# A change to a kernel

A Trainium2 kernel in Tile for eight cores. Each change is traced through the code before it is run; then its result is given, and at the end why.

## The inputs

From the reference program:

~~~python
kernel_name = 'mk_macaron_d2_jaxref_r8_6a3c23'
~~~

The reference program's inputs, by name, type and shape, before any split over the cores:

~~~text
L0_attn_hidden_states: bfloat16 [1, 1024, 512]
L0_attn_Wq: bfloat16 [512, 4096]
L0_attn_bq: bfloat16 [4096]
L0_attn_Wk: bfloat16 [512, 4096]
L0_attn_bk: bfloat16 [4096]
L0_attn_Wv: bfloat16 [512, 4096]
L0_attn_bv: bfloat16 [4096]
L0_attn_Wo: bfloat16 [4096, 512]
L0_attn_bo: bfloat16 [512]
L0_attn_gq: bfloat16 [4096]
L0_attn_gk: bfloat16 [4096]
L0_ffn_w12: bfloat16 [1024, 512]
L0_ffn_b12: bfloat16 [1024]
L0_ffn_w3: bfloat16 [512, 512]
L0_ffn_b3: bfloat16 [512]
L1_attn_Wq: bfloat16 [4096, 512]
L1_attn_bq: bfloat16 [4096]
L1_attn_Wk: bfloat16 [1024, 512]
L1_attn_bk: bfloat16 [1024]
L1_attn_Wv: bfloat16 [1024, 512]
L1_attn_bv: bfloat16 [1024]
L1_attn_Wo: bfloat16 [512, 4096]
L1_attn_M: bfloat16 [8, 128, 128]
L1_attn_z: bfloat16 [8, 128]
L1_ffn_w_gate: bfloat16 [1376, 512]
L1_ffn_w_up: bfloat16 [1376, 512]
L1_ffn_w_down: bfloat16 [512, 1376]
~~~

## The kernel

This version passes the check below.

~~~python
from contextlib import ExitStack
import concourse.bass as bass
from concourse import mybir
from concourse.masks import make_identity
BF = mybir.dt.bfloat16
F32 = mybir.dt.float32
I8 = mybir.dt.int8
AF = mybir.ActivationFunctionType
OP = mybir.AluOpType
AX = mybir.AxisListType
GROUPS = [list(range(8))]
NUDGE = 1.0 + 2.0**-22
HALF = 0.5 - 2.0**-16
SCALE = 128.0**-0.5
GOOD = 128 * 32 * 8
def input_shard_spec():
    c = ("core_a", "core_b", "hbm")
    return {
        "L0_attn_hidden_states": (None, c, None),
        "L0_attn_Wq": (None, c),
        "L0_attn_Wk": (None, c),
        "L0_attn_Wv": (None, c),
        "L0_attn_bq": (c,),
        "L0_attn_bk": (c,),
        "L0_attn_bv": (c,),
        "L0_attn_gq": (c,),
        "L0_attn_gk": (c,),
        "L0_attn_Wo": (c, None),
        "L1_attn_Wo": (None, c),
        "L1_attn_M": (c, None, None),
    }
class K:
    def __init__(self, tc, ins, outs, pools):
        self.tc, self.nc, self.ins, self.outs = tc, tc.nc, ins, outs
        self.const, self.work, self.ps = pools
        self.n = 0
    def one(self, shape, dt=BF, name=None, tag=None, bufs=1):
        self.n += 1
        name = name or f"c{self.n}"
        return self.const.tile(shape, dt, name=name, tag=tag or name, bufs=bufs)
    def stage(self, shape, name):
        return self.const.tile(shape, BF, name=name, tag="stage", bufs=4)
    def xr(self, dt=F32):
        return self.const.tile([128, 512], dt, name="xr", tag="xr", bufs=3)
    def psb(self, shape=(128, 512), dt=F32):
        return self.ps.tile(list(shape), dt, name="pb", tag="pb", bufs=4)
    def psa(self, shape=(128, 1024), dt=F32):
        return self.ps.tile(list(shape), dt, name="pa", tag="pa", bufs=2)
    def evac(self, eng, out, in_):
        if eng == "v":
            self.nc.vector.tensor_copy(out, in_)
        else:
            self.nc.scalar.copy(out, in_)
    def load(self):
        nc, ins = self.nc, self.ins
        self.x0 = self.one([128, 512], BF, "x0")
        nc.sync.dma_start(self.x0[:], ins["L0_attn_hidden_states"][0])
        w12 = self.one([128, 8, 512], BF, "w12n", "A")
        v = ins["L0_ffn_w12"].rearrange("(m p) i -> p m i", p=128)
        nc.scalar.dma_start(w12[:, 0:4], v[:, 0:4])
        nc.sync.dma_start(w12[:, 4:8], v[:, 4:8])
        self.ident = self.one([128, 128], BF, "ident")
        make_identity(nc, self.ident[:])
        self.mhalf = self.one([128, 1], F32, "mhalf")
        nc.vector.memset(self.mhalf[:], -0.5)
        self.ones = self.one([128, 512], BF, "ones")
        nc.vector.memset(self.ones[:], 1.0)
        self.b12 = self.one([128, 1024], BF, "b12r")
        nc.vector.memset(self.b12[:], 0.0)
        nc.scalar.dma_start(self.b12[0:1, :], ins["L0_ffn_b12"][:].unsqueeze(0))
        self.bq1 = self.one([128, 8, 128], BF, "bq1r")
        nc.vector.memset(self.bq1[:], 0.0)
        w3 = self.stage([128, 4, 512], "w3n")
        nc.sync.dma_start(w3[:], ins["L0_ffn_w3"].rearrange("(m p) i -> p m i", p=128))
        self.b3 = self.one([128, 512], BF, "b3b")
        nc.scalar.dma_start(self.b3[:], ins["L0_ffn_b3"][:].unsqueeze(0).to_broadcast([128, 512]))
        self.W = {}
        self.raw = dict(w12=w12, w3=w3)
        gate = ins["L1_ffn_w_gate"]
        up = ins["L1_ffn_w_up"]
        def big(src, tile):
            nc.sync.dma_start(tile[:], src.rearrange("(m p) i -> p m i", p=128))
        def tail(src, tile):
            nc.sync.dma_start(tile[:, 0:2], src[1024:1280].rearrange("(m p) i -> p m i", p=128))
            nc.sync.dma_start(tile[0:96, 2], src[1280:1376])
        def wload(i, nm):
            nc.sync.dma_start(wqkv[:, i], ins["L0_attn_" + nm].rearrange("(k p) n -> p k n", p=128))
            self.W[nm] = wqkv[:, i]
        g01 = self.work.tile([128, 8, 512], BF, name="g01", tag="P")
        big(gate[0:1024], g01)
        u01 = self.work.tile([128, 8, 512], BF, name="u01", tag="P")
        big(up[0:1024], u01)
        wqkv = self.one([128, 3, 4, 512], BF, "wqkv", "wqkv")
        wload(0, "Wq")
        g2 = self.stage([128, 3, 512], "g2")
        tail(gate, g2)
        wload(1, "Wk")
        u2 = self.stage([128, 3, 512], "u2")
        tail(up, u2)
        rows = self.one([28, 128], BF, "rows")
        r = 0
        self.col = {}
        for nm, key, cnt in (("bq", "L0_attn_bq", 4), ("bk", "L0_attn_bk", 4),
                             ("bv", "L0_attn_bv", 4), ("gq", "L0_attn_gq", 4), ("gk", "L0_attn_gk", 4)):
            nc.sync.dma_start(rows[r:r + cnt], ins[key].rearrange("(h d) -> h d", d=128))
            self.col[nm] = r
            r += cnt
        nc.sync.dma_start(rows[r:r + 8], ins["L1_attn_z"][:, :])
        self.col["z"] = r
        self.rows = rows
        wload(2, "Wv")
        wq1 = self.one([128, 8, 512], BF, "wq1n", "v")
        nc.sync.dma_start(wq1[:], ins["L1_attn_Wq"].rearrange("(h g d) i -> d h g i", g=4, d=128)[:, :, 0])
        wo1 = self.stage([128, 4, 512], "wo1n")
        nc.sync.dma_start(wo1[:], ins["L1_attn_Wo"].rearrange("(m p) j -> p m j", p=128))
        m1 = self.one([128, 128], BF, "m1n")
        nc.sync.dma_start(m1[:], ins["L1_attn_M"][0])
        self.bo = self.one([128, 512], BF, "bob")
        nc.sync.dma_start(self.bo[:], ins["L0_attn_bo"][:].unsqueeze(0).to_broadcast([128, 512]))
        nc.sync.dma_start(self.bq1[0:1], ins["L1_attn_bq"].rearrange("(o h g d) -> o h g d", o=1, g=4, d=128)[:, :, 0])
        t = self.one([128, 4, 512], BF, "Wo")
        nc.sync.dma_start(t[:], ins["L0_attn_Wo"].rearrange("(h d) n -> d h n", d=128))
        self.W["Wo"] = t
        self.raw.update(wo1=wo1, m1=m1, g01=g01, g2=g2, u01=u01, u2=u2, wq1=wq1)
    def consts(self):
        nc = self.nc
        self.eps6 = self.one([128, 1], F32, "eps6")
        nc.vector.memset(self.eps6[:], 1e-6)
        self.gT = self.one([128, 4, 1408], BF, "gT")
        self.uT = self.one([128, 4, 1408], BF, "uT")
        nc.vector.memset(self.gT[:, :, 1376:1408], 0.0)
        nc.vector.memset(self.uT[:, :, 1376:1408], 0.0)
        self.E = self.one([128, 8, 128], BF, "E")
        nc.gpsimd.memset(self.E[:], 0.0)
        for off in (0, 8):
            nc.gpsimd.affine_select(out=self.E[:], in_=self.E[:], compare_op=OP.not_equal, fill=1.0,
                                    base=-off, pattern=[[-1, 8], [0, 128]], channel_multiplier=1)
        self.rh = []
        for i in range(3):
            t = self.one([128, 128], BF, f"rh{i}")
            nc.gpsimd.memset(t[:], 0.0)
            self.rh.append(t)
    def prep_cols(self):
        nc = self.nc
        p = self.psb([128, 28], BF)
        nc.tensor.transpose(p[:], self.rows[:], self.ident[0:28, 0:28])
        self.cols = self.one([128, 28], F32, "cols")
        nc.vector.tensor_copy(self.cols[:], p[:])
        z = self.col["z"]
        self.zT = self.one([128, 8], BF, "zT")
        nc.vector.tensor_copy(self.zT[:], self.cols[:, z:z + 8])
        g = self.one([128, 4], F32, "gqk")
        a, b = self.col["gq"], self.col["gk"]
        nc.vector.tensor_mul(g[:], self.cols[:, a:a + 4], self.cols[:, b:b + 4])
        self.gqk = self.one([128, 4], F32, "gqks")
        nc.vector.tensor_scalar(self.gqk[:], g[:], SCALE, None, op0=OP.mult)
        dummy = self.one([128, 1], F32, "dummy")
        nc.scalar.activation(dummy[:], self.eps6[:], AF.Sqrt)
    def transpose_w(self, dst, src, n_m, n_k, last=128, engs="vs"):
        nc = self.nc
        e = 0
        for k in range(n_k):
            kw = min(128, src.shape[2] - k * 128)
            for m0 in range(0, n_m, 8):
                ms = list(range(m0, min(n_m, m0 + 8)))
                p = self.psb([128, 1024], BF)
                w = 0
                for m in ms:
                    mw = last if m == n_m - 1 else 128
                    nc.tensor.transpose(p[0:kw, w:w + mw], src[0:mw, m, k * 128:k * 128 + kw], self.ident[0:mw, 0:mw])
                    w += mw
                self.evac(engs[e % len(engs)], dst[0:kw, k, m0 * 128:m0 * 128 + w], p[0:kw, 0:w])
                e += 1
    def prep_ffn0(self):
        self.w12T = self.one([128, 4, 1024], BF, "w12T")
        self.transpose_w(self.w12T, self.raw["w12"], 8, 4)
        self.w3T = self.one([128, 4, 512], BF, "w3T")
        self.transpose_w(self.w3T, self.raw["w3"], 4, 4)
    def late_in(self, dst, m0, src, ms, last, eng):
        nc = self.nc
        for a in range(0, len(ms), 4):
            grp = ms[a:a + 4]
            n = sum(last if m == ms[-1] else 128 for m in grp)
            c0 = (m0 + grp[0]) * 128
            p = self.psa([128, 4, 512], BF)
            for k in range(4):
                for j, m in enumerate(grp):
                    mw = last if m == ms[-1] else 128
                    nc.tensor.transpose(p[:, k, j * 128:j * 128 + mw], src[0:mw, m, k * 128:(k + 1) * 128],
                                        self.ident[0:mw, 0:mw])
            self.evac(eng, dst[:, :, c0:c0 + n], p[:, :, 0:n])
    def prep_late(self):
        r = self.raw
        self.wq1T = self.one([128, 4, 1024], BF, "wq1T")
        self.late_in(self.gT, 0, r["g01"], range(8), 128, "s")
        self.late_in(self.uT, 0, r["u01"], range(8), 128, "s")
        self.late_in(self.gT, 8, r["g2"], range(3), 96, "s")
        self.late_in(self.uT, 8, r["u2"], range(3), 96, "s")
    def prep_wq1(self):
        self.late_in(self.wq1T, 0, self.raw["wq1"], range(8), 128, "v")
    def load_down(self):
        self.dn = []
        for m in range(4):
            t = self.stage([128, 1376], "dn")
            self.nc.sync.dma_start(t[:], self.ins["L1_ffn_w_down"][m * 128:(m + 1) * 128])
            self.dn.append(t)
    def prep_down(self):
        nc = self.nc
        self.dT = self.one([128, 11, 512], BF, "dT", "wqkv")
        nc.vector.memset(self.dT[96:128, 10], 0.0)
        for m, t in enumerate(self.dn):
            for k0, k1 in ((0, 8), (8, 11)):
                p = self.psb([128, 8, 128], BF)
                for kk in range(k0, k1):
                    kw = 96 if kk == 10 else 128
                    nc.tensor.transpose(p[0:kw, kk - k0], t[:, kk * 128:kk * 128 + kw], self.ident[:])
                if k1 == 11:
                    nc.scalar.mul(self.dT[:, 8:10, m * 128:(m + 1) * 128], p[:, 0:2], 128.0)
                    nc.scalar.mul(self.dT[0:96, 10, m * 128:(m + 1) * 128], p[0:96, 2], 128.0)
                else:
                    nc.vector.tensor_scalar(self.dT[:, 0:8, m * 128:(m + 1) * 128], p[:], 128.0, None, op0=OP.mult)
    def fill(self, p, n):
        for i in range(n):
            self.nc.tensor.matmul(p[:], lhsT=self.ident[:], rhs=self.w12T[:, 0, 0:512], start=True, stop=True)
    def prep_mw(self):
        nc = self.nc
        p = self.psb()
        for m in range(4):
            for g in range(4):
                nc.tensor.matmul(p[:, m * 128:(m + 1) * 128], lhsT=self.raw["wo1"][:, m, g * 128:(g + 1) * 128],
                                 rhs=self.ident[:], start=(g == 0), stop=(g == 3))
        wf = self.one([128, 512], BF, "wof")
        nc.vector.tensor_copy(wf[:], p[:])
        p = self.psb([128, 128], BF)
        nc.tensor.transpose(p[:], self.raw["m1"][:], self.ident[:])
        mt = self.one([128, 128], BF, "m1T")
        nc.vector.tensor_copy(mt[:], p[:])
        p = self.psb()
        nc.tensor.matmul(p[:], lhsT=mt[:], rhs=wf[:], start=True, stop=True)
        self.mw = self.one([128, 512], BF, "mw")
        nc.vector.tensor_copy(self.mw[:], p[:])
    def exchange(self, out_t, in_t, **kw):
        with self.tc.collective(replica_groups=GROUPS, shared_outs=[out_t], sems=1) as cc:
            (s,) = cc.sems
            inc = cc.remote_dma_broadcast_einops(out_t, in_t, remote_sem=s, **kw)
            cc.wait_inc(s, inc, acquire=[out_t])
    def stats(self):
        return self.work.tile([128, 2, 6], F32, name="bst")
    def ln_T(self, x, st):
        nc = self.nc
        mv = self.work.tile([128, 2], F32, name="bmv")
        nc.vector.bn_aggr(mv[:], st)
        rs = self.work.tile([128, 1], F32, name="brs")
        nc.vector.tensor_scalar(mv[:, 1:2], mv[:, 1:2], 1e-5, None, op0=OP.add)
        nc.gpsimd.tensor_tensor(rs[:], mv[:, 1:2], self.mhalf[:], op=OP.pow)
        xh = self.work.tile([128, 512], BF, name="xh")
        nc.vector.tensor_scalar(xh[:], x, mv[:, 0:1], rs[:, 0:1], op0=OP.subtract, op1=OP.mult)
        p = self.psb([128, 512], BF)
        for k in range(4):
            nc.tensor.transpose(p[:, k * 128:(k + 1) * 128], xh[:, k * 128:(k + 1) * 128], self.ident[:])
        xt = self.work.tile([128, 4, 128], BF, name="xt")
        nc.vector.tensor_copy(xt[:].rearrange("p k t -> p (k t)"), p[:])
        return xt
    def ffn0(self, x, st, xb, out, fill, pre=None):
        nc = self.nc
        xt = self.ln_T(x, st)
        if pre:
            pre()
        pa = self.psb()
        pu = self.psb()
        for p, base in ((pa, 0), (pu, 4)):
            for m in range(4):
                c0 = (base + m) * 128
                nc.tensor.matmul(p[:, m * 128:(m + 1) * 128], lhsT=self.b12[:, c0:c0 + 128], rhs=self.ones[:, 0:128],
                                 start=True, stop=False)
                for k in range(4):
                    nc.tensor.matmul(p[:, m * 128:(m + 1) * 128], lhsT=self.w12T[:, k, c0:c0 + 128],
                                     rhs=xt[:, k], start=False, stop=(k == 3))
        sg = self.work.tile([128, 512], F32, name="sg0", tag="sg1")
        x4 = self.work.tile([128, 4, 128], BF, name="x4")
        nc.scalar.activation(sg[:], pa[:], AF.Silu)
        if fill:
            self.fill(pa, 3)
        nc.vector.tensor_tensor(x4[:].rearrange("p m t -> p (m t)"), pu[:], sg[:], op=OP.mult)
        so = self.stats()
        for hf in range(2):
            c = slice(hf * 256, hf * 256 + 256)
            p = self.psb()
            for m in range(4):
                nc.tensor.matmul(p[:, 0:256], lhsT=x4[:, m], rhs=self.w3T[:, m, c], start=(m == 0), stop=(m == 3))
            nc.vector.scalar_tensor_tensor(out[:, c], p[:, 0:256], 0.5, xb[:, c], op0=OP.mult, op1=OP.add)
            nc.vector.bn_stats(so[:, hf], out[:, c])
        if fill:
            self.fill(p, 7)
        return so
    def ffn1(self, x, st, out, last=False):
        nc = self.nc
        xt = self.ln_T(x, st)
        q = self.work.tile([128, 11, 128], BF, name="interq", tag="ctxT")
        for ms in ((0, 1, 2, 3), (4, 5, 6, 7), (8, 9), (10,)):
            pg, pu = self.psb(), self.psb()
            for p, wT in ((pg, self.gT), (pu, self.uT)):
                for j, m in enumerate(ms):
                    for k in range(4):
                        nc.tensor.matmul(p[:, j * 128:(j + 1) * 128], lhsT=wT[:, k, m * 128:(m + 1) * 128],
                                         rhs=xt[:, k], start=(k == 0), stop=(k == 3))
            n = len(ms) * 128
            sg = self.work.tile([128, 512], F32, name="sg1")
            nc.scalar.activation(sg[:, 0:n], pg[:, 0:n], AF.Silu, scale=1.0 / 128.0)
            v = self.work.tile([128, 512], F32, name="v1")
            nc.vector.scalar_tensor_tensor(v[:, 0:n], pu[:, 0:n], NUDGE, sg[:, 0:n], op0=OP.mult, op1=OP.mult)
            s = self.work.tile([128, 512], F32, name="tr")
            nc.scalar.activation(s[:, 0:n], v[:, 0:n], AF.Sign)
            i8 = self.work.tile([128, 512], I8, name="i8")
            nc.vector.scalar_tensor_tensor(i8[:, 0:n], s[:, 0:n], -0.5, v[:, 0:n], op0=OP.mult, op1=OP.add)
            nc.scalar.copy(q[:, ms[0]:ms[-1] + 1].rearrange("p m t -> p (m t)"), i8[:, 0:n])
        self.fill(pu, 3)
        so = self.stats()
        o8 = self.work.tile([128, 512], I8, name="o8", tag="i8")
        for hf in range(2):
            c = slice(hf * 256, hf * 256 + 256)
            p = self.psb()
            for m in range(11):
                nc.tensor.matmul(p[:, 0:256], lhsT=q[:, m], rhs=self.dT[:, m, c], start=(m == 0), stop=(m == 10))
            s = self.work.tile([128, 512], F32, name="s2", tag="tr")
            nc.scalar.activation(s[:, 0:256], p[:, 0:256], AF.Sign)
            nc.vector.scalar_tensor_tensor(o8[:, c], s[:, 0:256], -HALF, p[:, 0:256], op0=OP.mult, op1=OP.add)
            nc.vector.scalar_tensor_tensor(out[:, c], o8[:, c], 0.5, x[:, c], op0=OP.mult, op1=OP.add)
            if not last:
                nc.vector.bn_stats(so[:, hf], out[:, c])
        if not last:
            self.fill(p, 9)
        return so
    def attn1(self, x, st, out):
        nc = self.nc
        xt = self.ln_T(x, st)
        sq = self.work.tile([128, 8, 128], BF, name="sq", tag="ctxT")
        sn = self.work.tile([128, 8, 128], BF, name="sn", tag="ctxT")
        ps = []
        for g in range(2):
            p = self.psb()
            ps.append(p)
            for j in range(4):
                h = g * 4 + j
                nc.tensor.matmul(p[:, j * 128:(j + 1) * 128], lhsT=self.bq1[:, h], rhs=self.ones[:, 0:128],
                                 start=True, stop=False)
                for k in range(4):
                    nc.tensor.matmul(p[:, j * 128:(j + 1) * 128], lhsT=self.wq1T[:, k, h * 128:(h + 1) * 128],
                                     rhs=xt[:, k], start=False, stop=(k == 3))
        for g in range(2):
            p = ps[g]
            hs = slice(g * 4, g * 4 + 4)
            mn = self.work.tile([128, 512], F32, name="mn", tag="tr")
            ex = self.work.tile([128, 512], F32, name="ex", tag="sg1")
            nc.vector.tensor_scalar(mn[:], p[:], 0.0, None, op0=OP.min)
            nc.scalar.activation(ex[:], mn[:], AF.Exp)
            nc.vector.scalar_tensor_tensor(sq[:, hs].rearrange("p h t -> p (h t)"), p[:], 1.0, ex[:],
                                           op0=OP.add, op1=OP.max)
            pd = self.psb([128, 8])
            for h in range(g * 4, g * 4 + 4):
                nc.tensor.matmul(pd[:, h:h + 1], lhsT=sq[:, h], rhs=self.zT[:, h:h + 1], start=True, stop=True)
            self.fill(p, 3)
            dn = self.work.tile([128, 4], F32, name="den")
            nc.vector.tensor_scalar(dn[:], pd[:, hs], 1e-6, None, op0=OP.add)
            rb = self.rh[g]
            with nc.allow_low_precision(reason="bf16 matmul operand"):
                nc.vector.reciprocal(rb[:, hs], dn[:])
            pr = self.psb([128, 128], BF)
            nc.tensor.transpose(pr[:], rb[:], self.ident[:])
            rT = self.work.tile([128, 128], BF, name="rT")
            nc.vector.tensor_copy(rT[:], pr[:])
            p = self.psb()
            for j in range(4):
                nc.tensor.matmul(p[:, j * 128:(j + 1) * 128], lhsT=self.E[:, g * 4 + j], rhs=rT[:], start=True, stop=True)
            nc.vector.tensor_tensor(sn[:, hs].rearrange("p h t -> p (h t)"), p[:],
                                    sq[:, hs].rearrange("p h t -> p (h t)"), op=OP.mult)
        so = self.stats()
        for hf in range(2):
            c = slice(hf * 256, hf * 256 + 256)
            p = self.psb()
            for h in range(8):
                nc.tensor.matmul(p[:, 0:256], lhsT=sn[:, h], rhs=self.mwall[:, h, c], start=(h == 0), stop=(h == 7))
            nc.vector.tensor_tensor(out[:, c], p[:, 0:256], x[:, c], op=OP.add)
            nc.vector.bn_stats(so[:, hf], out[:, c])
        self.fill(p, 7)
        return so
    def qk_proj(self, nm, dst, bias):
        nc, xg = self.nc, self.xg
        sqs = []
        for h in range(4):
            p = self.psa()
            for half in range(2):
                for k in range(4):
                    nc.tensor.matmul(p[:, half * 512:(half + 1) * 512], lhsT=self.W[nm][:, k, h * 128:(h + 1) * 128],
                                     rhs=xg[:, half * 4:half * 4 + 4, k], start=(k == 0), stop=(k == 3))
            nc.scalar.activation(dst[:, h], p[:], AF.Identity, bias=self.cols[:, bias + h:bias + h + 1])
            sq = self.work.tile([128, 1024], BF, name="sqr", bufs=5)
            nc.vector.tensor_tensor(sq[:], dst[:, h], dst[:, h], op=OP.mult)
            sqs.append(sq)
        pst = self.psb([128, 8])
        for j in range(8):
            for h in range(4):
                nc.tensor.matmul(pst[:, j:j + 1], lhsT=sqs[h][:, j * 128:(j + 1) * 128],
                                 rhs=self.ones[:, 0:1], start=(h == 0), stop=(h == 3))
        sts = self.work.tile([128, 8], F32, name="sts")
        nc.vector.tensor_copy(sts[:], pst[:])
        stg = self.work.tile([128, 8, 8], F32, name="stg")
        self.exchange(stg[:], sts[:], repeat="R p f -> S p R f")
        return stg
    def rms_rows(self, stg, rh):
        nc = self.nc
        ss = self.work.tile([128, 8], F32, name="ss")
        nc.vector.tensor_reduce(ss[:], stg[:].rearrange("p r c -> p c r"), axis=AX.X, op=OP.add)
        rms = self.work.tile([128, 8], F32, name="rms")
        nc.scalar.activation(rms[:], ss[:], AF.Sqrt, bias=self.eps6[:], scale=1.0 / 4096.0)
        r = self.work.tile([128, 8], F32, name="rr")
        nc.vector.reciprocal(r[:], rms[:])
        nc.vector.tensor_copy(rh[:, 0:8], r[:])
        nc.vector.tensor_tensor(rh[:, 8:16], r[:], rh[:, 0:8], op=OP.subtract)
        p = self.psb([128, 128], BF)
        nc.tensor.transpose(p[:], rh[:], self.ident[:])
        rT = self.work.tile([128, 128], BF, name="rhT")
        nc.vector.tensor_copy(rT[:], p[:])
        out = []
        for half in range(2):
            p = self.psb()
            for j in range(4):
                nc.tensor.matmul(p[:, j * 128:(j + 1) * 128], lhsT=self.E[:, half * 4 + j], rhs=rT[:], start=True, stop=True)
            out.append(p)
        return out
    def qkv(self):
        nc, xg, c = self.nc, self.xg, self.col
        self.qr = self.one([128, 4, 1024], BF, "qr")
        self.kT = self.one([128, 4, 1024], BF, "kT")
        sgq = self.qk_proj("Wq", self.qr, c["bq"])
        sgk = self.qk_proj("Wk", self.kT, c["bk"])
        self.v = self.one([128, 8, 4, 129], BF, "v")
        nc.vector.memset(self.v[:, :, :, 128:129], 1.0)
        with self.tc.high_priority(offset=200):
            rows = self.rms_rows(sgq, self.rh[0])
            for half in range(2):
                sl = slice(half * 512, half * 512 + 512)
                for h in range(4):
                    nc.vector.scalar_tensor_tensor(self.qr[:, h, sl], self.qr[:, h, sl], self.gqk[:, h:h + 1],
                                                   rows[half][:], op0=OP.mult, op1=OP.mult)
        for j in range(8):
            p = self.psb()
            for k in range(4):
                nc.tensor.matmul(p[:], lhsT=xg[:, j, k], rhs=self.W["Wv"][:, k], start=(k == 0), stop=(k == 3))
            self.evac("s", self.v[:, j, :, 0:128], p[:].rearrange("p (h d) -> p h d", h=4))
        with self.tc.high_priority(offset=60):
            rows = self.rms_rows(sgk, self.rh[1])
            for h in range(4):
                for half in range(2):
                    sl = slice(half * 512, half * 512 + 512)
                    nc.vector.tensor_tensor(self.kT[:, h, sl], self.kT[:, h, sl], rows[half][:], op=OP.mult)
        nc.vector.memset(self.rh[0][:, 8:16], 0.0)
        nc.vector.memset(self.rh[1][:, 0:16], 0.0)
    def scores(self, ch, h):
        nc = self.nc
        sl = slice(ch * 512, ch * 512 + 512)
        P = self.work.tile([128, 8, 512], BF, name="P")
        for j2 in range(4):
            s = self.psa()
            for a in range(2):
                j = j2 * 2 + a
                nc.tensor.matmul(s[:, a * 512:(a + 1) * 512], lhsT=self.kT[:, h, j * 128:(j + 1) * 128],
                                 rhs=self.qr[:, h, sl], start=True, stop=True)
            nc.scalar.activation(P[:, j2 * 2:j2 * 2 + 2].rearrange("p a q -> p (a q)"), s[:], AF.Exp)
        return P
    def pv(self, u, h, P, ctxT):
        nc = self.nc
        bv = self.col["bv"] + h
        pT = self.psb([128, 512], BF)
        for i2 in range(2):
            pv = self.psb([128, 2, 129])
            for a in range(2):
                i = i2 * 2 + a
                for j in range(8):
                    nc.tensor.matmul(pv[:, a], lhsT=P[:, j, i * 128:(i + 1) * 128], rhs=self.v[:, j, h],
                                     start=(j == 0), stop=(j == 7))
            rl = self.L[:, u, i2 * 2:i2 * 2 + 2].unsqueeze(2)
            nc.vector.reciprocal(rl, pv[:, :, 128:129])
            cx = self.work.tile([128, 2, 128], BF, name="cx")
            nc.vector.tensor_tensor(cx[:], pv[:, :, 0:128], rl.to_broadcast([128, 2, 128]), op=OP.mult)
            for a in range(2):
                i = i2 * 2 + a
                nc.tensor.transpose(pT[:, i * 128:(i + 1) * 128], cx[:, a], self.ident[:])
        nc.vector.tensor_scalar(ctxT[:, h], pT[:], self.cols[:, bv:bv + 1], None, op0=OP.add)
    def oproj(self, ch, ctxT):
        nc = self.nc
        for i in range(4):
            p = self.psb()
            for h in range(4):
                nc.tensor.matmul(p[:], lhsT=ctxT[:, h, i * 128:(i + 1) * 128], rhs=self.W["Wo"][:, h],
                                 start=(h == 0), stop=(h == 3))
            self.evac("v", self.osb[:, ch * 4 + i, 0:512], p[:])
    def attention(self):
        nc = self.nc
        self.osb = self.one([128, 8, 514], BF, "osb", "B")
        self.L = self.one([128, 8, 4], F32, "L")
        units = [(ch, h) for ch in range(2) for h in range(4)]
        ctx = [self.work.tile([128, 4, 512], BF, name=f"ctxT{i}", tag="ctxT") for i in range(2)]
        P = {}
        for i in range(len(units) + 1):
            if i < len(units):
                P[i] = self.scores(*units[i])
            if i > 0:
                ch, h = units[i - 1]
                self.pv(i - 1, h, P.pop(i - 1), ctx[ch])
            if i == 5:
                self.oproj(0, ctx[0])
        g = self.one([128, 32], F32, "grd")
        gs = self.one([128, 1], F32, "grs")
        Lf = self.L[:].rearrange("p u i -> p (u i)")
        nc.vector.tensor_scalar(g[:], Lf, 1e-30, None, op0=OP.is_ge)
        nc.vector.scalar_tensor_tensor(g[:], Lf, 1e30, g[:], op0=OP.is_le, op1=OP.mult)
        nc.vector.tensor_reduce(gs[:], g[:], axis=AX.X, op=OP.add)
        nc.vector.tensor_copy(self.osb[:, :, 512:514], gs[:].unsqueeze(1).to_broadcast([128, 8, 2]))
        self.oproj(1, ctx[1])
    def attention_safe(self):
        nc = self.nc
        ctx = [self.work.tile([128, 4, 512], BF, name=f"ctxS{i}", tag="ctxT") for i in range(2)]
        for ch in range(2):
            for h in range(4):
                pT = self.psb([128, 512], BF)
                for i in range(4):
                    q0 = ch * 512 + i * 128
                    s = self.psa()
                    for a in range(2):
                        nc.tensor.matmul(s[:, a * 512:(a + 1) * 512], lhsT=self.qr[:, h, q0:q0 + 128],
                                         rhs=self.kT[:, h, a * 512:(a + 1) * 512], start=True, stop=True)
                    mx = self.work.tile([128, 1], F32, name="mx", tag="ss")
                    nc.vector.tensor_reduce(mx[:], s[:], axis=AX.X, op=OP.max)
                    nc.vector.tensor_scalar(mx[:], mx[:], -1.0, None, op0=OP.mult)
                    l = self.work.tile([128, 1], F32, name="lsum", tag="rms")
                    Pq = self.work.tile([128, 1024], BF, name="Pq", tag="sqr", bufs=5)
                    nc.scalar.activation(Pq[:], s[:], AF.Exp, bias=mx[:, 0:1], accum_out=l[:])
                    nc.vector.reciprocal(l[:], l[:])
                    pt = self.psb([128, 8, 128], BF)
                    for j in range(8):
                        nc.tensor.transpose(pt[:, j], Pq[:, j * 128:(j + 1) * 128], self.ident[:])
                    PT = self.work.tile([128, 8, 128], BF, name="PT", tag="P")
                    nc.vector.tensor_copy(PT[:], pt[:])
                    pv = self.psb([128, 128])
                    for j in range(8):
                        nc.tensor.matmul(pv[:], lhsT=PT[:, j], rhs=self.v[:, j, h, 0:128], start=(j == 0), stop=(j == 7))
                    cx = self.work.tile([128, 128], BF, name="cxs", tag="cx")
                    nc.vector.tensor_scalar(cx[:], pv[:], l[:, 0:1], None, op0=OP.mult)
                    nc.tensor.transpose(pT[:, i * 128:(i + 1) * 128], cx[:], self.ident[:])
                bv = self.col["bv"] + h
                nc.vector.tensor_scalar(ctx[ch][:, h], pT[:], self.cols[:, bv:bv + 1], None, op0=OP.add)
            self.oproj(ch, ctx[ch])
    def post(self, x, hb3, prep=None):
        nc = self.nc
        rcv = self.one([128, 8, 514], BF, "rcv", "A")
        self.exchange(rcv[:], self.osb[:], rearrange="R p S f -> S p R f")
        if prep:
            prep()
        xbo = self.xr()
        nc.gpsimd.tensor_tensor(xbo[:], x[:], self.bo[:], op=OP.add)
        x2 = self.xr()
        st = self.stats()
        for hf in range(2):
            c = slice(hf * 256, hf * 256 + 256)
            p = self.psb()
            for r in range(8):
                nc.tensor.matmul(p[:, 0:256], lhsT=self.ident[:], rhs=rcv[:, r, c], start=(r == 0), stop=(r == 7))
            nc.vector.tensor_tensor(x2[:, c], p[:, 0:256], xbo[:, c], op=OP.add)
            nc.vector.bn_stats(st[:, hf], x2[:, c])
        self.fill(p, 7)
        if prep:
            tot = self.one([128, 1], BF, "tot")
            with nc.allow_low_precision(reason="small integers"):
                nc.vector.tensor_reduce(tot[:], rcv[:, :, 512:513].rearrange("p r c -> p c r"), axis=AX.X, op=OP.add)
            self.tot = tot
        xb2 = self.xr()
        nc.gpsimd.tensor_tensor(xb2[:], x2[:], hb3[:], op=OP.add)
        x3 = self.xr()
        st = self.ffn0(x2[:], st, xb2[:], x3[:], True)
        if prep:
            pc = self.psb([128, 8])
            nc.tensor.matmul(pc[0:1, 0:1], lhsT=self.tot[:], rhs=self.ones[:, 0:1], start=True, stop=True)
            self.cnt = self.one([1, 1], mybir.dt.int32, "cnt")
            nc.vector.tensor_copy(self.cnt[:], pc[0:1, 0:1])
        x4 = self.xr()
        st = self.ffn1(x3[:], st, x4[:])
        x5 = self.xr()
        st = self.attn1(x4[:], st, x5[:])
        x6 = self.one([128, 512], BF, "x6")
        self.ffn1(x5[:], st, x6[:], last=True)
        ov = self.outs[0][0].rearrange("(r p) f -> p r f", r=8)
        fin = self.one([128, 2, 8, 256], BF, "fin", "A")
        for hf in range(2):
            self.exchange(fin[:, hf], x6[:, hf * 256:hf * 256 + 256], repeat="R p f -> S p R f")
        for hf in range(2):
            (nc.sync, nc.scalar)[hf].dma_start(ov[:, :, hf * 256:hf * 256 + 256], fin[:, hf])
def kernel(tc, ins, outs):
    nc = tc.nc
    with ExitStack() as es:
        const = es.enter_context(tc.tile_pool(name="const", bufs=1))
        work = es.enter_context(tc.tile_pool(name="work", bufs=2))
        ps = es.enter_context(tc.psum_pool(name="ps", bufs=2))
        k = K(tc, ins, outs, (const, work, ps))
        k.load()
        st = k.stats()
        for hf in range(2):
            nc.vector.bn_stats(st[:, hf], k.x0[:, hf * 256:hf * 256 + 256])
        x = k.one([128, 512], F32, "xres0")
        hb3 = k.one([128, 512], F32, "hb3")
        xb = k.xr()
        k.prep_ffn0()
        st = k.ffn0(k.x0[:], st, xb[:], x[:], False, pre=lambda: (
            nc.gpsimd.tensor_scalar(hb3[:], k.b3[:], 0.5, None, op0=OP.mult),
            nc.gpsimd.tensor_tensor(xb[:], k.x0[:], hb3[:], op=OP.add)))
        xt = k.ln_T(x[:], st)
        k.xg = k.one([128, 8, 4, 128], BF, "xg", "A")
        k.exchange(k.xg[:], xt[:], repeat="R p k t -> S p R k t")
        k.consts()
        k.prep_cols()
        k.prep_late()
        k.qkv()
        k.prep_wq1()
        k.prep_mw()
        k.load_down()
        k.mwall = k.one([128, 8, 512], BF, "mwall", "C")
        k.exchange(k.mwall[:], k.mw[:], repeat="R p f -> S p R f")
        k.attention()
        k.post(x, hb3, prep=k.prep_down)
        good = nc.values_load(k.cnt[:], min_val=0, max_val=GOOD)
        with tc.If(good < GOOD):
            k.attention_safe()
            k.post(x, hb3)
~~~

## The check

Each version is built for the chip and then run in the instruction-level simulator with its race detector on. The run must end, and the outputs must be finite and agree with the reference within bounds. A version can fail by a data race, a semaphore race, a deadlock, NaN or inf, wrong values, a read of memory that it has not written, or a refusal by the build. The simulator fills memory that was never written with NaN and refuses most reads of bytes that still belong to an earlier tile. Tile gives a tile its slot at its first write; tiles of one tag take their slots in the order in which the code first writes them, while other ready work may be reordered; a deadlock over slots is found when the kernel is built.

## Change 1, to the kernel above

~~~diff
--- before.py
+++ after.py
@@ -83,18 +83,15 @@
         def tail(src, tile):
             nc.sync.dma_start(tile[:, 0:2], src[1024:1280].rearrange("(m p) i -> p m i", p=128))
             nc.sync.dma_start(tile[0:96, 2], src[1280:1376])
-        def wload(i, nm):
-            nc.sync.dma_start(wqkv[:, i], ins["L0_attn_" + nm].rearrange("(k p) n -> p k n", p=128))
-            self.W[nm] = wqkv[:, i]
         g01 = self.work.tile([128, 8, 512], BF, name="g01", tag="P")
         big(gate[0:1024], g01)
+        self.wqkv = self.one([128, 3, 4, 512], BF, "wqkv", "wqkv")
+        self.wload(0, "Wq")
+        self.wload(1, "Wk")
+        g2 = self.stage([128, 3, 512], "g2")
+        tail(gate, g2)
         u01 = self.work.tile([128, 8, 512], BF, name="u01", tag="P")
         big(up[0:1024], u01)
-        wqkv = self.one([128, 3, 4, 512], BF, "wqkv", "wqkv")
-        wload(0, "Wq")
-        g2 = self.stage([128, 3, 512], "g2")
-        tail(gate, g2)
-        wload(1, "Wk")
         u2 = self.stage([128, 3, 512], "u2")
         tail(up, u2)
         rows = self.one([28, 128], BF, "rows")
@@ -102,15 +99,20 @@
         self.col = {}
         for nm, key, cnt in (("bq", "L0_attn_bq", 4), ("bk", "L0_attn_bk", 4),
                              ("bv", "L0_attn_bv", 4), ("gq", "L0_attn_gq", 4), ("gk", "L0_attn_gk", 4)):
-            nc.sync.dma_start(rows[r:r + cnt], ins[key].rearrange("(h d) -> h d", d=128))
+            nc.scalar.dma_start(rows[r:r + cnt], ins[key].rearrange("(h d) -> h d", d=128))
             self.col[nm] = r
             r += cnt
-        nc.sync.dma_start(rows[r:r + 8], ins["L1_attn_z"][:, :])
+        nc.scalar.dma_start(rows[r:r + 8], ins["L1_attn_z"][:, :])
         self.col["z"] = r
         self.rows = rows
-        wload(2, "Wv")
-        wq1 = self.one([128, 8, 512], BF, "wq1n", "v")
-        nc.sync.dma_start(wq1[:], ins["L1_attn_Wq"].rearrange("(h g d) i -> d h g i", g=4, d=128)[:, :, 0])
+        self.raw.update(g01=g01, g2=g2, u01=u01, u2=u2)
+    def wload(self, i, nm):
+        self.nc.sync.dma_start(self.wqkv[:, i], self.ins["L0_attn_" + nm].rearrange("(k p) n -> p k n", p=128))
+        self.W[nm] = self.wqkv[:, i]
+    def load_late(self, after):
+        nc, ins = self.nc, self.ins
+        nc.vector.tensor_copy(self.wqkv[0:1, 2, 0, 0:1], after)
+        self.wload(2, "Wv")
         wo1 = self.stage([128, 4, 512], "wo1n")
         nc.sync.dma_start(wo1[:], ins["L1_attn_Wo"].rearrange("(m p) j -> p m j", p=128))
         m1 = self.one([128, 128], BF, "m1n")
@@ -121,11 +123,9 @@
         t = self.one([128, 4, 512], BF, "Wo")
         nc.sync.dma_start(t[:], ins["L0_attn_Wo"].rearrange("(h d) n -> d h n", d=128))
         self.W["Wo"] = t
-        self.raw.update(wo1=wo1, m1=m1, g01=g01, g2=g2, u01=u01, u2=u2, wq1=wq1)
+        self.raw.update(wo1=wo1, m1=m1)
     def consts(self):
         nc = self.nc
-        self.eps6 = self.one([128, 1], F32, "eps6")
-        nc.vector.memset(self.eps6[:], 1e-6)
         self.gT = self.one([128, 4, 1408], BF, "gT")
         self.uT = self.one([128, 4, 1408], BF, "uT")
         nc.vector.memset(self.gT[:, :, 1376:1408], 0.0)
@@ -154,8 +154,6 @@
         nc.vector.tensor_mul(g[:], self.cols[:, a:a + 4], self.cols[:, b:b + 4])
         self.gqk = self.one([128, 4], F32, "gqks")
         nc.vector.tensor_scalar(self.gqk[:], g[:], SCALE, None, op0=OP.mult)
-        dummy = self.one([128, 1], F32, "dummy")
-        nc.scalar.activation(dummy[:], self.eps6[:], AF.Sqrt)
     def transpose_w(self, dst, src, n_m, n_k, last=128, engs="vs"):
         nc = self.nc
         e = 0
@@ -171,11 +169,21 @@
                     w += mw
                 self.evac(engs[e % len(engs)], dst[0:kw, k, m0 * 128:m0 * 128 + w], p[0:kw, 0:w])
                 e += 1
-    def prep_ffn0(self):
+    def prep_w12(self):
+        nc = self.nc
+        p = self.psa()
+        for i in range(7):
+            nc.tensor.matmul(p[:, 0:512], lhsT=self.ones[:, 0:128], rhs=self.ones[:], start=True, stop=True)
         self.w12T = self.one([128, 4, 1024], BF, "w12T")
-        self.transpose_w(self.w12T, self.raw["w12"], 8, 4)
         self.w3T = self.one([128, 4, 512], BF, "w3T")
-        self.transpose_w(self.w3T, self.raw["w3"], 4, 4)
+        for half in range(2):
+            for k0 in (0, 2):
+                p = self.psb([128, 2, 512], BF)
+                for kk in range(2):
+                    for j in range(4):
+                        nc.tensor.transpose(p[:, kk, j * 128:(j + 1) * 128],
+                                            self.raw["w12"][:, half * 4 + j, (k0 + kk) * 128:(k0 + kk + 1) * 128], self.ident[:])
+                self.evac("vs"[k0 // 2], self.w12T[:, k0:k0 + 2, half * 512:(half + 1) * 512], p[:])
     def late_in(self, dst, m0, src, ms, last, eng):
         nc = self.nc
         for a in range(0, len(ms), 4):
@@ -188,16 +196,29 @@
                     mw = last if m == ms[-1] else 128
                     nc.tensor.transpose(p[:, k, j * 128:j * 128 + mw], src[0:mw, m, k * 128:(k + 1) * 128],
                                         self.ident[0:mw, 0:mw])
-            self.evac(eng, dst[:, :, c0:c0 + n], p[:, :, 0:n])
+            self.evac(eng[a // 4], dst[:, :, c0:c0 + n], p[:, :, 0:n])
     def prep_late(self):
         r = self.raw
         self.wq1T = self.one([128, 4, 1024], BF, "wq1T")
-        self.late_in(self.gT, 0, r["g01"], range(8), 128, "s")
-        self.late_in(self.uT, 0, r["u01"], range(8), 128, "s")
+        self.late_in(self.gT, 0, r["g01"], range(8), 128, "ss")
         self.late_in(self.gT, 8, r["g2"], range(3), 96, "s")
-        self.late_in(self.uT, 8, r["u2"], range(3), 96, "s")
+        self.late_in(self.uT, 0, r["u01"], range(8), 128, "sv")
+        self.late_in(self.uT, 8, r["u2"], range(3), 96, "v")
+    def load_wq1(self):
+        v = self.ins["L1_attn_Wq"].rearrange("(h g d) i -> d h g i", g=4, d=128)
+        self.wq1 = []
+        for i in range(4):
+            t = self.work.tile([128, 2, 512], BF, name="wq1n", tag="sqr", bufs=4)
+            self.nc.sync.dma_start(t[:], v[:, i * 2:i * 2 + 2, 0])
+            self.wq1.append(t)
     def prep_wq1(self):
-        self.late_in(self.wq1T, 0, self.raw["wq1"], range(8), 128, "v")
+        nc = self.nc
+        for i, t in enumerate(self.wq1):
+            p = self.psb([128, 4, 256], BF)
+            for k in range(4):
+                for j in range(2):
+                    nc.tensor.transpose(p[:, k, j * 128:(j + 1) * 128], t[:, j, k * 128:(k + 1) * 128], self.ident[:])
+            self.evac("sv"[i % 2], self.wq1T[:, :, i * 256:(i + 1) * 256], p[:])
     def load_down(self):
         self.dn = []
         for m in range(4):
@@ -207,7 +228,6 @@
     def prep_down(self):
         nc = self.nc
         self.dT = self.one([128, 11, 512], BF, "dT", "wqkv")
-        nc.vector.memset(self.dT[96:128, 10], 0.0)
         for m, t in enumerate(self.dn):
             for k0, k1 in ((0, 8), (8, 11)):
                 p = self.psb([128, 8, 128], BF)
@@ -219,6 +239,8 @@
                     nc.scalar.mul(self.dT[0:96, 10, m * 128:(m + 1) * 128], p[0:96, 2], 128.0)
                 else:
                     nc.vector.tensor_scalar(self.dT[:, 0:8, m * 128:(m + 1) * 128], p[:], 128.0, None, op0=OP.mult)
+                    if m == 3:
+                        nc.vector.memset(self.dT[96:128, 10], 0.0)
     def fill(self, p, n):
         for i in range(n):
             self.nc.tensor.matmul(p[:], lhsT=self.ident[:], rhs=self.w12T[:, 0, 0:512], start=True, stop=True)
@@ -246,12 +268,15 @@
             cc.wait_inc(s, inc, acquire=[out_t])
     def stats(self):
         return self.work.tile([128, 2, 6], F32, name="bst")
+    def bn(self, st, hf, x):
+        self.nc.vector.bn_stats(st[:, hf], x)
+        if hf == 0:
+            self.nc.gpsimd.tensor_scalar(st[:, 0, 2:3], st[:, 0, 2:3], 512 * 1e-5, None, op0=OP.add)
     def ln_T(self, x, st):
         nc = self.nc
         mv = self.work.tile([128, 2], F32, name="bmv")
-        nc.vector.bn_aggr(mv[:], st)
+        nc.vector.bn_aggr(mv[:], st[:])
         rs = self.work.tile([128, 1], F32, name="brs")
-        nc.vector.tensor_scalar(mv[:, 1:2], mv[:, 1:2], 1e-5, None, op0=OP.add)
         nc.gpsimd.tensor_tensor(rs[:], mv[:, 1:2], self.mhalf[:], op=OP.pow)
         xh = self.work.tile([128, 512], BF, name="xh")
         nc.vector.tensor_scalar(xh[:], x, mv[:, 0:1], rs[:, 0:1], op0=OP.subtract, op1=OP.mult)
@@ -289,7 +314,7 @@
             for m in range(4):
                 nc.tensor.matmul(p[:, 0:256], lhsT=x4[:, m], rhs=self.w3T[:, m, c], start=(m == 0), stop=(m == 3))
             nc.vector.scalar_tensor_tensor(out[:, c], p[:, 0:256], 0.5, xb[:, c], op0=OP.mult, op1=OP.add)
-            nc.vector.bn_stats(so[:, hf], out[:, c])
+            self.bn(so, hf, out[:, c])
         if fill:
             self.fill(p, 7)
         return so
@@ -327,7 +352,7 @@
             nc.vector.scalar_tensor_tensor(o8[:, c], s[:, 0:256], -HALF, p[:, 0:256], op0=OP.mult, op1=OP.add)
             nc.vector.scalar_tensor_tensor(out[:, c], o8[:, c], 0.5, x[:, c], op0=OP.mult, op1=OP.add)
             if not last:
-                nc.vector.bn_stats(so[:, hf], out[:, c])
+                self.bn(so, hf, out[:, c])
         if not last:
             self.fill(p, 9)
         return so
@@ -352,10 +377,10 @@
             hs = slice(g * 4, g * 4 + 4)
             mn = self.work.tile([128, 512], F32, name="mn", tag="tr")
             ex = self.work.tile([128, 512], F32, name="ex", tag="sg1")
-            nc.vector.tensor_scalar(mn[:], p[:], 0.0, None, op0=OP.min)
-            nc.scalar.activation(ex[:], mn[:], AF.Exp)
-            nc.vector.scalar_tensor_tensor(sq[:, hs].rearrange("p h t -> p (h t)"), p[:], 1.0, ex[:],
-                                           op0=OP.add, op1=OP.max)
+            nc.vector.tensor_scalar(mn[:], p[:], 0.0, None, op0=OP.max)
+            nc.scalar.activation(ex[:], p[:], AF.Exp)
+            nc.vector.scalar_tensor_tensor(sq[:, hs].rearrange("p h t -> p (h t)"), ex[:], 1.0, mn[:],
+                                           op0=OP.min, op1=OP.add)
             pd = self.psb([128, 8])
             for h in range(g * 4, g * 4 + 4):
                 nc.tensor.matmul(pd[:, h:h + 1], lhsT=sq[:, h], rhs=self.zT[:, h:h + 1], start=True, stop=True)
@@ -381,7 +406,7 @@
             for h in range(8):
                 nc.tensor.matmul(p[:, 0:256], lhsT=sn[:, h], rhs=self.mwall[:, h, c], start=(h == 0), stop=(h == 7))
             nc.vector.tensor_tensor(out[:, c], p[:, 0:256], x[:, c], op=OP.add)
-            nc.vector.bn_stats(so[:, hf], out[:, c])
+            self.bn(so, hf, out[:, c])
         self.fill(p, 7)
         return so
     def qk_proj(self, nm, dst, bias):
@@ -394,7 +419,7 @@
                     nc.tensor.matmul(p[:, half * 512:(half + 1) * 512], lhsT=self.W[nm][:, k, h * 128:(h + 1) * 128],
                                      rhs=xg[:, half * 4:half * 4 + 4, k], start=(k == 0), stop=(k == 3))
             nc.scalar.activation(dst[:, h], p[:], AF.Identity, bias=self.cols[:, bias + h:bias + h + 1])
-            sq = self.work.tile([128, 1024], BF, name="sqr", bufs=5)
+            sq = self.work.tile([128, 1024], BF, name="sqr", bufs=4)
             nc.vector.tensor_tensor(sq[:], dst[:, h], dst[:, h], op=OP.mult)
             sqs.append(sq)
         pst = self.psb([128, 8])
@@ -409,14 +434,14 @@
         return stg
     def rms_rows(self, stg, rh):
         nc = self.nc
-        ss = self.work.tile([128, 8], F32, name="ss")
-        nc.vector.tensor_reduce(ss[:], stg[:].rearrange("p r c -> p c r"), axis=AX.X, op=OP.add)
-        rms = self.work.tile([128, 8], F32, name="rms")
-        nc.scalar.activation(rms[:], ss[:], AF.Sqrt, bias=self.eps6[:], scale=1.0 / 4096.0)
-        r = self.work.tile([128, 8], F32, name="rr")
-        nc.vector.reciprocal(r[:], rms[:])
-        nc.vector.tensor_copy(rh[:, 0:8], r[:])
-        nc.vector.tensor_tensor(rh[:, 8:16], r[:], rh[:, 0:8], op=OP.subtract)
+        ss = self.work.tile([128, 4, 8], F32, name="ss")
+        nc.gpsimd.tensor_tensor(ss[:], stg[:, 0:4], stg[:, 4:8], op=OP.add)
+        nc.gpsimd.tensor_tensor(ss[:, 0:2], ss[:, 0:2], ss[:, 2:4], op=OP.add)
+        nc.gpsimd.tensor_tensor(ss[:, 0], ss[:, 0], ss[:, 1], op=OP.add)
+        nc.gpsimd.tensor_scalar(ss[:, 1], ss[:, 0], 1.0 / 4096.0, 1e-6, op0=OP.mult, op1=OP.add)
+        nc.gpsimd.tensor_tensor(ss[:, 2], ss[:, 1], self.mhalf[:].to_broadcast([128, 8]), op=OP.pow)
+        nc.gpsimd.tensor_copy(rh[:, 0:8], ss[:, 2])
+        nc.gpsimd.tensor_tensor(rh[:, 8:16], ss[:, 2], rh[:, 0:8], op=OP.subtract)
         p = self.psb([128, 128], BF)
         nc.tensor.transpose(p[:], rh[:], self.ident[:])
         rT = self.work.tile([128, 128], BF, name="rhT")
@@ -471,7 +496,7 @@
     def pv(self, u, h, P, ctxT):
         nc = self.nc
         bv = self.col["bv"] + h
-        pT = self.psb([128, 512], BF)
+        cxs = []
         for i2 in range(2):
             pv = self.psb([128, 2, 129])
             for a in range(2):
@@ -483,9 +508,10 @@
             nc.vector.reciprocal(rl, pv[:, :, 128:129])
             cx = self.work.tile([128, 2, 128], BF, name="cx")
             nc.vector.tensor_tensor(cx[:], pv[:, :, 0:128], rl.to_broadcast([128, 2, 128]), op=OP.mult)
-            for a in range(2):
-                i = i2 * 2 + a
-                nc.tensor.transpose(pT[:, i * 128:(i + 1) * 128], cx[:, a], self.ident[:])
+            cxs.append(cx)
+        pT = self.psb([128, 512], BF)
+        for i in range(4):
+            nc.tensor.transpose(pT[:, i * 128:(i + 1) * 128], cxs[i // 2][:, i % 2], self.ident[:])
         nc.vector.tensor_scalar(ctxT[:, h], pT[:], self.cols[:, bv:bv + 1], None, op0=OP.add)
     def oproj(self, ch, ctxT):
         nc = self.nc
@@ -530,11 +556,11 @@
                     for a in range(2):
                         nc.tensor.matmul(s[:, a * 512:(a + 1) * 512], lhsT=self.qr[:, h, q0:q0 + 128],
                                          rhs=self.kT[:, h, a * 512:(a + 1) * 512], start=True, stop=True)
-                    mx = self.work.tile([128, 1], F32, name="mx", tag="ss")
+                    mx = self.work.tile([128, 1], F32, name="mx")
                     nc.vector.tensor_reduce(mx[:], s[:], axis=AX.X, op=OP.max)
                     nc.vector.tensor_scalar(mx[:], mx[:], -1.0, None, op0=OP.mult)
-                    l = self.work.tile([128, 1], F32, name="lsum", tag="rms")
-                    Pq = self.work.tile([128, 1024], BF, name="Pq", tag="sqr", bufs=5)
+                    l = self.work.tile([128, 1], F32, name="lsum")
+                    Pq = self.work.tile([128, 1024], BF, name="Pq", tag="sqr", bufs=4)
                     nc.scalar.activation(Pq[:], s[:], AF.Exp, bias=mx[:, 0:1], accum_out=l[:])
                     nc.vector.reciprocal(l[:], l[:])
                     pt = self.psb([128, 8, 128], BF)
@@ -567,7 +593,7 @@
             for r in range(8):
                 nc.tensor.matmul(p[:, 0:256], lhsT=self.ident[:], rhs=rcv[:, r, c], start=(r == 0), stop=(r == 7))
             nc.vector.tensor_tensor(x2[:, c], p[:, 0:256], xbo[:, c], op=OP.add)
-            nc.vector.bn_stats(st[:, hf], x2[:, c])
+            self.bn(st, hf, x2[:, c])
         self.fill(p, 7)
         if prep:
             tot = self.one([128, 1], BF, "tot")
@@ -575,9 +601,9 @@
                 nc.vector.tensor_reduce(tot[:], rcv[:, :, 512:513].rearrange("p r c -> p c r"), axis=AX.X, op=OP.add)
             self.tot = tot
         xb2 = self.xr()
-        nc.gpsimd.tensor_tensor(xb2[:], x2[:], hb3[:], op=OP.add)
         x3 = self.xr()
-        st = self.ffn0(x2[:], st, xb2[:], x3[:], True)
+        st = self.ffn0(x2[:], st, xb2[:], x3[:], True,
+                       pre=lambda: nc.gpsimd.tensor_tensor(xb2[:], x2[:], hb3[:], op=OP.add))
         if prep:
             pc = self.psb([128, 8])
             nc.tensor.matmul(pc[0:1, 0:1], lhsT=self.tot[:], rhs=self.ones[:, 0:1], start=True, stop=True)
@@ -591,8 +617,11 @@
         self.ffn1(x5[:], st, x6[:], last=True)
         ov = self.outs[0][0].rearrange("(r p) f -> p r f", r=8)
         fin = self.one([128, 2, 8, 256], BF, "fin", "A")
-        for hf in range(2):
-            self.exchange(fin[:, hf], x6[:, hf * 256:hf * 256 + 256], repeat="R p f -> S p R f")
+        with self.tc.collective(replica_groups=GROUPS, shared_outs=[fin[:]], sems=2) as cc:
+            incs = [cc.remote_dma_broadcast_einops(fin[:, hf], x6[:, hf * 256:hf * 256 + 256], remote_sem=cc.sems[hf],
+                                                   repeat="R p f -> S p R f") for hf in range(2)]
+            for hf in range(2):
+                cc.wait_inc(cc.sems[hf], incs[hf], acquire=[fin[:, hf]])
         for hf in range(2):
             (nc.sync, nc.scalar)[hf].dma_start(ov[:, :, hf * 256:hf * 256 + 256], fin[:, hf])
 def kernel(tc, ins, outs):
@@ -605,28 +634,32 @@
         k.load()
         st = k.stats()
         for hf in range(2):
-            nc.vector.bn_stats(st[:, hf], k.x0[:, hf * 256:hf * 256 + 256])
+            k.bn(st, hf, k.x0[:, hf * 256:hf * 256 + 256])
         x = k.one([128, 512], F32, "xres0")
         hb3 = k.one([128, 512], F32, "hb3")
         xb = k.xr()
-        k.prep_ffn0()
+        k.prep_w12()
         st = k.ffn0(k.x0[:], st, xb[:], x[:], False, pre=lambda: (
             nc.gpsimd.tensor_scalar(hb3[:], k.b3[:], 0.5, None, op0=OP.mult),
-            nc.gpsimd.tensor_tensor(xb[:], k.x0[:], hb3[:], op=OP.add)))
+            nc.gpsimd.tensor_tensor(xb[:], k.x0[:], hb3[:], op=OP.add),
+            k.late_in(k.w3T, 0, k.raw["w3"], range(4), 128, "s")))
         xt = k.ln_T(x[:], st)
         k.xg = k.one([128, 8, 4, 128], BF, "xg", "A")
         k.exchange(k.xg[:], xt[:], repeat="R p k t -> S p R k t")
+        k.load_late(xt[0:1, 0, 0:1])
+        dummy = k.one([128, 1], F32, "dummy")
+        nc.scalar.activation(dummy[:], xt[:, 0, 0:1], AF.Exp)
         k.consts()
         k.prep_cols()
         k.prep_late()
         k.qkv()
-        k.prep_wq1()
         k.prep_mw()
         k.load_down()
+        k.load_wq1()
         k.mwall = k.one([128, 8, 512], BF, "mwall", "C")
         k.exchange(k.mwall[:], k.mw[:], repeat="R p f -> S p R f")
         k.attention()
-        k.post(x, hb3, prep=k.prep_down)
+        k.post(x, hb3, prep=lambda: (k.prep_down(), k.prep_wq1()))
         good = nc.values_load(k.cnt[:], min_val=0, max_val=GOOD)
         with tc.If(good < GOOD):
             k.attention_safe()
~~~

### Trace

1. Hunks in order.
- `load`: `wload` becomes a method. Sync loads run g01, Wq, Wk, g2, u01, u2. `rows` DMAs move to the scalar queue.
- `load_late(after)`: a one-element copy into `wqkv[0:1, 2, 0, 0:1]`, then Wv, `wo1` (tag "stage"), m1, bo, bq1, Wo.
- `eps6` and the Sqrt `dummy` go.
- `prep_w12`: warm-up matmuls into a "pa" tile; w12T through `[128, 2, 512]` "pb" tiles; w3T by `late_in` in `pre`.
- `late_in`: one engine letter per group.
- `load_wq1`/`prep_wq1`: four `[128, 2, 512]` tiles, tag "sqr", bufs 5 to 4.
- `prep_down`: memset of `dT[96:128, 10]` moves to m == 3.
- `bn`: eps added into `st[:, 0, 2:3]` on gpsimd.
- `attn1`: elu form rewritten.
- `rms_rows`: onto gpsimd.
- `pv`: pT allocated after both pv tiles.
- `attention_safe`: own tags "mx" and "lsum".
- `post`: xb2 moves into `pre`; `fin` uses one collective with two semaphores.

2. Names. `self.W = {}` and `self.raw = dict(w12=w12, w3=w3)` precede the first `self.wload(0, "Wq")`, and `self.wqkv` is set one line before it. `raw` gets g01, g2, u01, u2 in `load`, then wo1, m1 in `load_late`. Does anything still use `eps6`? `rms_rows` was the user, now `1e-6` is an immediate, and the dummy activation reads xt. No stale name is left.

3. Late loads. Wv is read by `qkv`, bo by `xbo`, bq1 by `attn1`, wo1 and m1 by `prep_mw`, all written after `k.load_late(...)` in code. The marker copy and the Wv DMA write the same element; the copy is an ordinary Tile write, so the DMA is ordered behind it and overwrites it. bq1 rows 1 to 127 still come from the memset in `load`.

4. Tag "stage", 4 slots. First writes: w3n, g2, u2, wo1n, then four dn. dn 0 needs w3n released, which `late_in(k.w3T, ...)` does in the first ffn0; dn 1 and 2 need g2 and u2, read in `prep_late`; dn 3 needs wo1n, read in `prep_mw`. All of these readers precede `k.load_down()`, and none waits on a dn tile. No cycle.

5. Tag "sqr", 4 slots of 2048 B. `qk_proj("Wq")` fills slots 0 to 3 and the `pst` matmuls read all four; h = 0 of Wk takes slot 0 after that. Could four held tiles starve the loop? Exactly four are alive before `pst`, so no fifth is asked for. wq1n tiles 0 to 3 follow Wk's `pst`; their readers are in `prep_wq1`, before `attention_safe` asks for Pq with the matching `bufs=4`. The tile size, 2 × 512 × 2 = 2048 B, equals sqr's.

6. `prep_w12`. For half = 1, k0 = 2, kk = 1, j = 3: source `w12[:, 7, 384:512]` goes to `p[:, 1, 384:512]`, then to `w12T[:, 3, 896:1024]`, the right block. The tile is 2 × 512 × 2 = 2048 B, one bank. The warm-up operands are `ones`, memset in `load`; output `p[:, 0:512]` is one fp32 bank and is never read.

7. `late_in` letters: 8 blocks give a = 0, 4, so indices 0 and 1 of "ss" and "sv"; 3 or 4 blocks give index 0. For w3, four blocks, c0 = 0, n = 512, writing all of w3T. For g2, n = 128 + 128 + 96 = 352, columns 1024 to 1375, meeting the zeroed 1376 to 1407. No index falls outside.

8. `prep_wq1`: i = 0, j = 1 is head 1, columns 128 to 255; i = 3, j = 1 is head 7, columns 896 to 1023. The tile `p` is 4 × 256 × 2 = 2048 B.

9. `prep_down`. With m = 3, k1 = 8 the else branch runs, so the memset is always reached. It covers partitions 96 to 127 of block 10, while the ScalarE writes cover `[0:96, 10]`. ffn1 reads `dT[:, 10, c]` over 128 partitions afterwards: all bytes written. dT still waits for wqkv's last Wv matmul through the shared tag.

10. `bn`. Is column 2 the right statistic? A six-value record over 256 elements matches count, mean, count × variance for even and odd elements; adding 512 × 1e-5 to one sum of squares over 512 elements raises the aggregated variance by exactly 1e-5. The Trainium skill does not give this layout, so this stays a residual doubt, though the factor 512 fits it and would not fit a plain variance. The gpsimd operand is fp32 in SBUF, and `bn_aggr` reads st after both writers. Every caller passes a tile, so `st[:]` works.

11. elu. Old: max(p + 1, exp(min(p, 0))). New: min(exp(p), 1) + max(p, 0). For p = -1: 0.368 + 0. For p = 2: 1 + 2 = 3. These agree. Overflow of `ex` needs p above about 88; p is a projection of a normalised row, whose scale is not printed. The min would clip an infinity to 1 in any case. Only PSUM reads by ACT and DVE occur, on one tile that Tile orders per bank.

12. `rms_rows`. ss sums R 0..3 with 4..7, then 2, then 1; the mean goes to `ss[:, 1]`, whose old value was consumed on the previous line. The power -0.5 goes to `ss[:, 2]`, and the rh halves are `[:, 0:8]` and `[:, 8:16]`. All operands are in SBUF, so the Trainium skill's ban (PSUM page) on GpSimd touching PSUM is not met. Each lane reads only its own partitions, so no Q7 core needs another's output.

13. `pv` slots: pv, pv, pT use three of four "pb" slots; both cx tiles stay alive with two slots, and their only later readers are the four transposes. The next unit's cx waits for those transposes, which wait for nothing newer. Closed.

14. "xr", 3 slots: first writes remain xbo, x2, xb2, x3; xb2 is written in `pre`, before `out`. x3 needs xbo's slot, free once x2 is written. No cycle.

15. `fin`. One collective shares all of `fin`; two broadcasts go to disjoint halves, each with its own semaphore, `cc.sems[hf]`, and its own increment. The Trainium skill (DMA page) warns that two in-flight DMAs sharing one semaphore can satisfy a wait early; separate semaphores avoid this. Each output DMA reads the half acquired. The helper's internals are not printed.

16. Weighing. No printed line yields a fault. Space shrinks: tag "sqr" gives up one slot of 2048 B, and the other tags change by little. The riskiest new accesses are the two-semaphore exchange, closed by `cc.wait_inc(cc.sems[hf], incs[hf], acquire=[fin[:, hf]])`, and the statistics column in `bn`, supported by the 512 factor. The forecast is that this version should pass, with wrong values as the likeliest alternative.

Verdict before the run: it passes the check (chance of passing: 82 in 100).

### Result

The version produced NaN or inf.

~~~text
concourse.bass_interp.WorkerFailure: Worker process crashed during simulation: 1 (exit code 1), 2 (exit code 1), 3 (exit code 1), 4 (exit code 1), 5 (exit code 1), 6 (exit code 1), 7 (exit code 1), 8 (exit code 1)
Worker 1 raised bass_rust.NonfiniteError: dt.float32@pb_1810_set:[[512, 128], [1, 512]]_acted has 9134 nonfinite elements, 13.9373779296875%
(The other workers' errors are in this exception's `raised`, and on stderr.)
~~~

## Why change 1 failed

Another version passed the same check. Against the failing version:

~~~diff
--- before.py
+++ after.py
@@ -377,10 +377,10 @@
             hs = slice(g * 4, g * 4 + 4)
             mn = self.work.tile([128, 512], F32, name="mn", tag="tr")
             ex = self.work.tile([128, 512], F32, name="ex", tag="sg1")
-            nc.vector.tensor_scalar(mn[:], p[:], 0.0, None, op0=OP.max)
-            nc.scalar.activation(ex[:], p[:], AF.Exp)
-            nc.vector.scalar_tensor_tensor(sq[:, hs].rearrange("p h t -> p (h t)"), ex[:], 1.0, mn[:],
-                                           op0=OP.min, op1=OP.add)
+            nc.vector.tensor_scalar(mn[:], p[:], 0.0, None, op0=OP.min)
+            nc.scalar.activation(ex[:], mn[:], AF.Exp)
+            nc.vector.scalar_tensor_tensor(sq[:, hs].rearrange("p h t -> p (h t)"), p[:], 0.0, ex[:],
+                                           op0=OP.max, op1=OP.add)
             pd = self.psb([128, 8])
             for h in range(g * 4, g * 4 + 4):
                 nc.tensor.matmul(pd[:, h:h + 1], lhsT=sq[:, h], rhs=self.zT[:, h:h + 1], start=True, stop=True)
~~~

The message names a float32 PSUM tile `pb` of 512 columns, suffixed `_acted`, with 9134 nonfinite elements; 9134 of 128 × 512 = 65536 is the printed 13.94%. The repair touches only `attn1`, changes one activation there and passes, so the activation is `nc.scalar.activation(ex[:], p[:], AF.Exp)`.

Before, `mn` was min(p, 0), so Exp saw nothing above 0. The change makes `mn` the max and feeds Exp the raw projection `p`. In fp32, exp overflows above about 88.7. The size of `p` is not printed, but the count says about one element in seven passed that point. `op0=OP.min` with `1.0` would then turn inf into 1, giving 1 + p, the right value; but the checker stops at the activation's result, before that line runs.

The rule comes from the message: a nonfinite result of the activation is itself a failure, even if a later instruction removes it. The repair restores `op0=OP.min` and `mn[:]` as Exp's input, and uses max(p, 0) + exp(min(p, 0)); the infinity is never made, so it is cured, not hidden.

On a chip only the checker objects, likely: the min would clip an infinity to 1 and leave a finite, correct result (not run). The Trainium skill describes saturation for large inputs and gives no fault.

The trace in hindsight. Step 11 went wrong. It reached the exact place, saw that "Overflow of `ex` needs p above about 88", and closed it with "The min would clip an infinity to 1 in any case." That assumed only outputs count. The check fails on NaN or inf, and the trace never asked whether an intermediate infinity trips it. The removed line `nc.scalar.activation(ex[:], mn[:], AF.Exp)`, with `mn` from `op0=OP.min`, showed a bound on Exp's input being dropped, with no other bound on `p` printed: normalised rows limit `xt`, not the weights `wq1T`. Its remark on PSUM reads by ACT and DVE hides no fault: in `ffn1` of the passing kernel, the `AF.Sign` activation and a VectorE instruction already read one tile `p`.

Step 16 ranked the exchange and the statistics column as riskiest and left Exp out. Step 10's doubt about `bn` is eased: the version that passed keeps that code.

To carry over. When an edit moves a clamp from before an Exp to after it, ask what bounds the Exp's input; here the check refuses an infinity where it is produced, even though the next instruction would clip it.
